# A change to a kernel

A Trainium2 kernel in raw Bass. Each change is traced through the code before it is run; then its result is given, and at the end why.

## The inputs

From the reference program:

~~~python
kernel_name = 'mk_vit_tower_d2_tok_img768_r4_90d567'
~~~

The reference program's inputs, by name, type and shape:

~~~text
x: float32 [64, 3, 224, 224]
L0_tok_W: float32 [192, 768]
L0_tok_b: float32 [192]
L0_tok_class_token: float32 [1, 192]
L0_tok_pos_embed: float32 [197, 192]
L0_attn_proj_w: float32 [192, 192]
L0_attn_proj_b: float32 [192]
L0_ffn_w_fc: float32 [768, 192]
L0_ffn_b_fc: float32 [768]
L0_ffn_w_proj: float32 [192, 768]
L0_ffn_b_proj: float32 [192]
L0_ffn_alpha_e: float32 [3]
L0_ffn_alpha_r: float32 [3]
L1_attn_W_qkv: float32 [192, 2304]
L1_attn_W_0: float32 [768, 192]
L1_ffn_w1: float32 [768, 192]
L1_ffn_b1: float32 [768]
L1_ffn_alpha_w1: float32 [768]
L1_ffn_alpha_a1: float32 [192]
L1_ffn_w2: float32 [192, 768]
L1_ffn_b2: float32 [192]
L1_ffn_alpha_w2: float32 [192]
L1_ffn_alpha_a2: float32 [768]
~~~

## The kernel

This version passes the check below. Parts that the changes do not touch are left out, as marked.

~~~python
from contextlib import ExitStack
import numpy as np
import concourse.bass as bass
from concourse import mybir
F32 = mybir.dt.float32
F16 = mybir.dt.float16
BF16 = mybir.dt.bfloat16
I32 = mybir.dt.int32
ALU = mybir.AluOpType
ACT = mybir.ActivationFunctionType
AX = mybir.AxisListType
P = 128
D = 192
KH = 96
LO = D - P
PATCH_K = 6
SEQ = 197
TAIL = SEQ - P
ROWS = (P, TAIL)
COLS = (slice(0, P), slice(P, SEQ))
# ... lines 21 to 25 left out
NQ = 64
NK = SEQ - NQ
NK1 = P - NQ
# ... lines 29 to 33 left out
PARTS = ((0, 0), (0, 1), (1, 0))
FIRST = P - TAIL
REST = TAIL - FIRST
# ... lines 37 to 42 stand in the diff
        def sb(name, shape, dt=F32):
            return ctx.enter_context(nc.sbuf_tensor(name, shape, dt))
        S = {
            "h": sb("h", [P, n_img, 2, D]),
            "stats": sb("stats", [P, n_img * 2, 6]),
            "mean": sb("mean", [P, n_img * 2]),
            "moments": sb("moments", [P, n_img * 2, 2]),
            "shift": sb("shift", [P, n_img * 2]),
            "growth": sb("growth", [P, n_img * 2]),
            "rstd": sb("rstd", [P, n_img * 2]),
            "ident": sb("ident", [P, P]),
            "ident16": sb("ident16", [P, P], F16),
            "ident_b": sb("ident_b", [P, P], BF16),
            "pw": sb("pw", [P, 2, 3, D], F16),
            "pb": sb("pb", [P, D]),
# ... lines 58 to 61 left out
            "wqkv": sb("wqkv", [P, 2, 2, 3 * HID], F16),
            "wo": sb("wo", [P, 2, HC, D], F16),
# ... lines 64 to 99 left out
def stage_tools(nc, ctx):
    def sb(name, shape, dt=F32):
        return ctx.enter_context(nc.sbuf_tensor(name, shape, dt))
    def ps(name, shape, dt=F32):
        return ctx.enter_context(nc.psum_tensor(name, shape, dt))
    def sem(name):
        return ctx.enter_context(nc.semaphore(name))
    return sb, ps, sem
def ahead(s):
    return s.count("'") - s.count("^")
def later(value):
    return not (isinstance(value, int) and value <= 0)
def rounds(eng, order, count, step, after=None, first=1):
    after = after or {}
    shifts = [ahead(s) for s in order]
    tails = [k - ahead(s) for s in order for k in after.get(s.strip("'^"), {})]
    def round_of(i, like):
        for s in order:
            if 0 <= like + ahead(s) < count:
                step(s.strip("'^"), i + ahead(s), like + ahead(s))
            if isinstance(i, int):
                extra = after.get(s.strip("'^"), {}).get(i + ahead(s))
                if extra:
                    extra()
    start = max([first - min(shifts)] + [k + 1 for k in tails])
    turns = (count - max(shifts) - start) // 2
    turns = turns if turns >= 2 else 0
    for i in range(-max(shifts), start):
        round_of(i, i)
    if turns:
        with eng.Fori(0, turns) as u:
            for k in range(2):
                round_of(2 * u + start + k, start + k)
    for i in range(start + 2 * turns, count - min(shifts)):
        round_of(i, i)
def embed_attend(nc, A, S, n_img):
    h, RAW_FROM, RAW_SIZE = S["h"], 50, 13 * 2 * D
    count = n_img // 2
    SP = SEQ + 1
    SCALE = float(16) ** -0.5
    LAST_NORM = 15
    PIECES = PATCH_K // 2
# ... lines 142 to 148 stand in the diff
        sb, ps, sem = stage_tools(nc, ctx)
        if n_img * 2 * D >= RAW_FROM * 2 * D + RAW_SIZE:
            flat = h[:].rearrange("p i c d -> p (i c d)")
            free, front = flat[:, RAW_FROM * 2 * D:], flat[:, 10 * 2 * D:RAW_FROM * 2 * D]
        else:
            free, front = sb("raw_weights", [P, RAW_SIZE])[:], sb("raw_tokens", [P, 4 * 2 * D])[:]
# ... lines 155 to 166 left out
        a_a1 = raw(P, D)
        a_a2 = raw(P, HID)
        c1b = raw(P, D)
# ... lines 170 to 175 stand in the diff
        below = sb("below", [P, 2, 3])
        EDGES = sorted({r * e for r in RATIO_CHOICES for e in EMBED_CHOICES})
        SPANS = [slice(lo, hi) for lo, hi in zip([0] + EDGES, EDGES)]
# ... lines 179 to 184 left out
        moments, growth, shift = S["moments"], S["growth"], S["shift"]
        ones = sb("ones", [P, P], F16)
        pb_high = sb("pb_high", [P, D], F16)
# ... lines 188 to 195 stand in the diff
        pr = [sb(f"pr{b}", [P, NK]) for b in range(2)]
        prs = [sb(f"prs{b}", [P, 2, NK], F16) for b in range(2)]
        pt = [sb(f"pt{b}", [P, 2, 2 * P], F16) for b in range(2)]
        o = [sb(f"o{b}", [P, 3, 2, NQ], F16) for b in range(2)]
# ... lines 200 to 205 left out
        tokens = [ps(f"tokens{m}", [P, 512]) for m in range(2)]
        bank_x = [ps(f"bank_x{part}", [KH, 2, 2, 256], F16) for part in range(2)]
        bank_s = ps("bank_s", [P, 512])
# ... lines 209 to 218 stand in the diff
        root_step_done = sem("a_root_step_done")
        (constants, aggregated, xn_made, xn_hi, xn_split, turned_x, xt_taken, scored, max_found, max_made, exp_made, sum_inverted, pr_hi, pr_split,
         turned_p, pt_done, mixed, o_hi, o_split, projected, h_done) = map(sem, (
             "a_constants", "a_aggregated", "a_xn_made", "a_xn_hi", "a_xn_split", "a_turned_x", "a_xt_taken", "a_scored", "a_max_found", "a_max_made",
             "a_exp_made", "a_sum_inverted", "a_pr_hi", "a_pr_split", "a_turned_p", "a_pt_done", "a_mixed", "a_o_hi", "a_o_split",
             "a_projected", "a_h_done"))
# ... lines 225 to 230 stand in the diff
        def own(m):
            return slice(m * NQ, (m + 1) * NQ)
        with nc.Block() as block:
            @block.sync
            def _(sp):
                def load(s, p, like):
                    b = like % 2
# ... lines 238 to 244 stand in the diff
                def load_quantised():
                    for dst, src in quantised_loads:
# ... lines 247 to 258 stand in the diff
                last.then_inc(constants, 1)
                pool.wait_ge(constants, 1)
                def job(s, p, like):
                    b, kind = like % 2, s[0]
                    if kind == "l":
# ... lines 264 to 271 stand in the diff
                        return
                    moment = lambda k: mv[:, :, :, k].rearrange("p b j -> p (b j)")
                    both = bass.ds(4 * (p - 1), 8)
                    if n == 1:
                        pool.wait_ge(aggregated, p + 1)
                        last = g.tensor_tensor(var[:], moment(1), eps[:], ALU.add)
                    else:
                        pool.wait_ge(root_step_done, LAST_NORM * (p - 1) + 2 * n - 2)
                    if n == 2:
                        g.tensor_tensor(halved[:], var[:], minus_half[:], ALU.mult)
                        for k in range(2):
                            g.tensor_tensor(moments[:, both, k], zero[:], moment(k), ALU.add)
# ... lines 284 to 304 left out
            def _(act):
                def copy(dst, src):
                    return nc.scalar.activation(dst, src, ACT.Copy)
                def high_fc(k):
                    def make():
                        act.wait_ge(masked, 1)
                        for n, span in enumerate(SPANS):
                            last = nc.scalar.activation(S["fc"][:, 0, k, span], r_fc[:, k, span], ACT.Copy, scale=coef[:, k, n:n + 1])
                        last.then_inc(weights_hi, 1)
                    return make
                def high_fp():
                    act.wait_ge(masked, 2)
                    copy(S["fp"][:, 0], r_fp[:]).then_inc(weights_hi, 1)
                def job(s, p, like):
                    b, kind = like % 2, s[0]
# ... lines 320 to 328 stand in the diff
                            act.wait_ge(xn_split, p - 1)
                        for m in range(2):
                            for c in range(2):
# ... lines 332 to 335 left out
                    elif kind == "x":
                        act.wait_ge(xn_made, p + 1)
                        if later(p - 1):
# ... lines 339 to 349 left out
                    elif kind == "e":
# ... lines 351 to 357 left out
                        if later(p - 1):
                            act.wait_ge(turned_p, p - 1)
                        copy(prs[b][:, 0, :], pr[b][:]).then_inc(pr_hi, 1)
                    elif kind == "g":
                        act.wait_ge(mixed, p + 1)
                        act.wait_ge(sum_inverted, p + 1)
                        if later(p - 1):
                            act.wait_ge(projected, p - 1)
                        for m in range(2):
                            last = nc.scalar.activation(o[b][own(m), :, m], bank_o[own(m), 0:D].rearrange("p (r j) -> p j r", j=3), ACT.Copy,
                                                        scale=rinv[b][own(m), 0:1])
# ... lines 369 to 378 stand in the diff
                t = nc.tensor
                spare = tokens[0][:, 0:2 * D].rearrange("p (k d) -> p k d", k=2)
                last_steps = {("t", 4): 12, ("s", 3): 14, ("t", 3): 10, ("s", 2): 5, ("t", 2): 10, ("s", 1): 5, ("t", 1): 10, ("j", 1): 10}
                def work(n):
                    keep_working(t, n, spare, tok_w[:, 0, 0, 0:P], tok_w[:, 0, 0:2, :])
                def job(s, p, like):
                    b, kind = like % 2, s[0]
                    if isinstance(p, int) and (kind, count - p) in last_steps:
                        pe.wait_ge(taken[0], count)
                        work(last_steps[kind, count - p])
                    if kind == "E":
                        m = int(s[1])
# ... lines 391 to 408 stand in the diff
                        if later(p):
                            pe.wait_ge(xt_taken, p)
                        else:
                            pe.wait_ge(early_hi, 1)
                        for part in range(2):
                            for m in range(2):
                                for c in range(2):
                                    for k in range(2):
                                        last = t.transpose(bank_x[part][:, k, m, COLS[c]], xs[b][0:ROWS[c], part, m, c, k * KH:(k + 1) * KH],
# ... lines 418 to 450 left out
                    elif kind == "j":
                        pe.wait_ge(o_split, p + 1)
                        if later(p):
                            pe.wait_ge(h_done, p)
                        else:
                            pe.wait_ge(pb_split, 1)
                        t.matmul(bank_r[:, 0:D], ones[:], pb_two[:], start=True, stop=False)
                        for j in range(3):
                            for part in range(2):
                                last = t.matmul(bank_r[:, 0:D], o[b][:, j].rearrange("p m r -> p (m r)"), S["pw"][:, part, j, :],
# ... lines 461 to 466 stand in the diff
            def _(dve):
                done = [0]
                v = nc.vector
                def then(ins):
                    done[0] += 1
                    ins.then_inc(step, 1)
                    dve.wait_ge(step, done[0])
                def coefficients():
                    dve.wait_ge(masks_loaded, 16 * len(mask_loads))
                    for j, r in enumerate(RATIO_CHOICES):
                        for i, e in enumerate(EMBED_CHOICES):
# ... lines 478 to 492 left out
                    last.then_inc(masked, 1)
# ... lines 494 to 511 left out
                def mask_fp():
# ... lines 513 to 516 left out
                    last.then_inc(masked, 1)
# ... lines 518 to 523 left out
                def low_fc(k):
                    def make():
                        dve.wait_ge(weights_hi, k + 1)
# ... lines 527 to 531 left out
                def low_fp():
                    dve.wait_ge(weights_hi, 3)
                    then(v.tensor_tensor(S["fp"][:, 1], r_fp[:], S["fp"][:, 0], ALU.subtract))
                def means():
                    dve.wait_ge(quantised_loaded, 16 * len(quantised_loads))
# ... lines 537 to 540 left out
                    then(v.tensor_scalar(m2[:], m2[:], 1.0 / HID, None, ALU.mult))
                    then(v.reciprocal(S["inv_a2"][:], m2[:]))
                def job(s, p, like):
# ... lines 544 to 555 stand in the diff
                        last.then_inc(counted[n], 1)
                    elif kind == "r":
                        for m in range(2):
                            dve.wait_ge(counted[m], p + 1)
                        if later(p - b):
# ... lines 561 to 580 left out
                    elif kind == "p":
                        dve.wait_ge(pr_hi, p + 1)
                        v.tensor_tensor(prs[b][:, 1, :], pr[b][:], prs[b][:, 0, :], ALU.subtract).then_inc(pr_split, 1)
# ... lines 584 to 600 left out
                    elif kind == "s":
                        dve.wait_ge(h_done, p + 1)
                        v.memset(gate[:, 3:4], 0.0)
                        for m in range(2):
                            v.bn_stats(S["stats"][0:NQ, 2 * (2 * p + m), :], h[0:NQ, 2 * p + m, 0, :])
# ... lines 606 to 608 left out
                v.memset(ones[:], 1.0)
                v.memset(part[:], 0.0)
                v.memset(c1b[:], 0.0)
# ... lines 612 to 617 stand in the diff
                then(v.tensor_copy(pb_high[:], S["pb"][:]))
                then(v.tensor_tensor(pb_rest[:], S["pb"][:], pb_high[:], ALU.subtract))
                then(v.tensor_scalar(pb_row[:], pb_high[:], S["ident"][:, 0:1], None, ALU.mult))
                v.scalar_tensor_tensor(out=pb_two[:], in0=pb_rest[:], scalar=S["ident"][:, 1:2], in1=pb_row[:], op0=ALU.mult, op1=ALU.add)\
# ... lines 622 to 627 stand in the diff
def norm_tables(nc, sb, sem, S, tag, keys=False):
    n = S["mean"].shape[1]
    tmp = [sb(f"{tag}_tmp{k}", [P, n])[:] for k in range(3)] if keys else [S["shift"][:], S["growth"][:], S["moments"][:, :, 0]]
    step, root_ready = sem(f"{tag}_step"), sem(f"{tag}_root_ready")
# ... lines 632 to 635 left out
    def vector(dve):
        done = [0]
        def then(ins):
            done[0] += 1
            ins.then_inc(step, 1)
            dve.wait_ge(step, done[0])
# ... lines 642 to 645 left out
        then(v.scalar_tensor_tensor(out=tmp[0], in0=tmp[0], scalar=half / 2, in1=tmp[0], op0=ALU.mult, op1=ALU.mult))
# ... lines 647 to 663 left out
    def scalar(act):
        act.wait_ge(step, VARIANCE)
# ... lines 666 to 684 left out
def mlp_0(nc, A, S, n_img):
    h, hl, mean, rstd = S["h"], left_tokens(S), S["mean"], S["rstd"]
    count = n_img // 2
# ... lines 688 to 691 left out
    DVE_ORDER = "n' w0 w1 w2 w3 w4 w5 x' f^".split()
    with ExitStack() as ctx:
        sb, ps, sem = stage_tools(nc, ctx)
# ... lines 695 to 711 left out
        (keys_added, xn_made, turned, xt_hi, xt_split, fc_made, gelu_made, hid_hi, hid_split, made_y, bias_added, h_done) = map(sem, (
            "m_keys_added", "m_xn_made", "m_turned", "m_xt_hi", "m_xt_split", "m_fc_made", "m_gelu_made", "m_hid_hi", "m_hid_split", "m_made_y",
            "m_bias_added", "m_h_done"))
        (quantised_loaded, qkv_loaded, wo_loaded, step, keys_scaled, weights_hi, quantised_done, qkv_done) = map(sem, (
            "m_quantised_loaded", "m_qkv_loaded", "m_wo_loaded", "m_step", "m_keys_scaled", "m_weights_hi", "m_quantised_done", "m_qkv_done"))
        norm_v, norm_s = norm_tables(nc, sb, sem, S, "n1", keys=True)
        quantised_loads = [(r_w1, A["w1"]), (a_w1, A["alpha_w1_rows"]), (a_w1c, A["alpha_w1_cols"]), (r_w2, A["w2"]), (a_w2, A["alpha_w2"])]
        with nc.Block() as block:
            @block.sync
            def _(sp):
                for dst, src in quantised_loads:
                    sp.dma_start(dst, src).then_inc(quantised_loaded, 16)
                for p in range(count):
                    if p == 16:
                        sp.wait_ge(quantised_done, 1)
                        for k in range(2):
                            sp.dma_start(r_qkv[:, k], A["wqkv"][:, k]).then_inc(qkv_loaded, 16)
                    if p == 22:
                        sp.wait_ge(qkv_done, 1)
                        sp.dma_start(r_wo, A["wo"]).then_inc(wo_loaded, 16)
                    m, row = divmod(p, LEFT_PAIRS)
                    sp.wait_ge(h_done, p + 1)
                    sp.dma_start(h[TAIL:P, 2 * p, 1, :], h[0:FIRST, 2 * p + 1, 1, :]).then_inc(S["moved"], 16)
                    sp.dma_start(hl[row * REST:(row + 1) * REST, m, :], h[FIRST:TAIL, 2 * p + 1, 1, :]).then_inc(S["moved"], 16)
            @block.vector
            def _(dve):
                v = nc.vector
                done = [0]
                def then(ins):
                    done[0] += 1
                    ins.then_inc(step, 1)
                    dve.wait_ge(step, done[0])
                def scales():
                    dve.wait_ge(quantised_loaded, 16 * len(quantised_loads))
# ... lines 746 to 788 left out
                def low_wo():
                    dve.wait_ge(weights_hi, 5)
                    then(v.tensor_tensor(S["wo"][:, 1], r_wo[:], S["wo"][:, 0], ALU.subtract))
                def low_qkv(n):
                    k, part = n // 2, slice((n % 2) * QKV_PART, (n % 2 + 1) * QKV_PART)
                    def make():
                        dve.wait_ge(weights_hi, 1 + n)
                        then(v.tensor_tensor(S["wqkv"][:, 1, k, part], r_qkv[:, k, part], S["wqkv"][:, 0, k, part], ALU.subtract))
# ... lines 797 to 799 left out
                def job(s, p, like):
# ... lines 801 to 809 left out
                    elif kind == "x":
                        dve.wait_ge(xt_hi, p + 1)
                        v.tensor_tensor(xt[b][:, 2, :], bank_x[0][:, 0:PAIR], xt[b][:, 0, :], ALU.subtract)
                        v.tensor_tensor(xt[b][LO:P, 1, :], bank_x[1][LO:P, 0:PAIR], xt[b][LO:P, 1, :], ALU.subtract).then_inc(xt_split, 1)
                    elif kind == "w":
                        f = int(s[1])
                        dve.wait_ge(hid_hi, HC * p + f + 1)
                        v.tensor_tensor(hid[b][:, 1, f, :], act_out[(2 * b + f) % 4][:], hid[b][:, 0, f, :], ALU.subtract).then_inc(hid_split, 1)
# ... lines 818 to 846 left out
            def _(act):
                def copy(dst, src):
                    return nc.scalar.activation(dst, src, ACT.Copy)
# ... lines 850 to 855 left out
                def high_qkv(n):
                    k, part = n // 2, slice((n % 2) * QKV_PART, (n % 2 + 1) * QKV_PART)
                    def make():
                        act.wait_ge(keys_scaled, k + 1)
                        copy(S["wqkv"][:, 0, k, part], r_qkv[:, k, part]).then_inc(weights_hi, 1)
                    return make
                def high_wo():
                    act.wait_ge(wo_loaded, 16)
                    copy(S["wo"][:, 0], r_wo).then_inc(weights_hi, 1)
                def job(s, p, like):
# ... lines 866 to 884 left out
                    else:
                        f = int(s[1])
                        act.wait_ge(gelu_made, HC * p + f + 1)
                        copy(hid[b][:, 0, f, :], act_out[(2 * b + f) % 4][:]).then_inc(hid_hi, 1)
# ... lines 889 to 891 left out
            def _(pe):
# ... lines 893 to 895 left out
                def job(s, p, like):
                    b = like % 2
                    if s == "T":
# ... lines 899 to 903 left out
                        for m in range(2):
                            for c in range(2):
                                lo, x = m * SEQ + c * P, xn[b][0:ROWS[c], m, c, :]
# ... lines 907 to 921 left out
                    else:
# ... lines 923 to 925 left out
                        for m in range(2):
                            for c in range(2):
                                lo = m * SEQ + c * P
# ... lines 929 to 935 left out
def attention_1(nc, S, n_img):
# ... lines 937 to 939 left out
    FLIP_ROWS = (P, TAIL + 11)
# ... lines 941 to 945 left out
    DVE_ORDER = ("m5^ v2 n' r4^ w^^ r5^ q5 m0 v3 x' l4^ r0 m1 q0' o0^ q1' m2 r1 q2' "
                 "m3 q3' o1^ v0' r2 m4 r3 v1' q4' o2^").split()
    POOL_ORDER = ("p3^ p4^ l3^ p5^ k^^ p0 l5^ l0 p1 p2 l1 l2").split()
    JOBS = [s for s in PE_ORDER if s[0] in "xqvw"]
# ... lines 950 to 956 left out
    def job_before(s, i):
        at = JOBS.index(s) - 2
# ... lines 959 to 965 left out
    def later(value):
        return not (isinstance(value, int) and value <= 0)
    with ExitStack() as ctx:
        sb, ps, sem = stage_tools(nc, ctx)
# ... lines 970 to 989 left out
        flipped = [sem(f"b_flipped{r}") for r in range(3)]
        low_by_v, low_by_p = sem("b_low_by_v"), sem("b_low_by_p")
        ready = sem("b_ready")
        max_made = [sem(f"b_max_made{c}") for c in range(2)]
        freed = [sem(f"b_freed{c}") for c in range(2)]
        (xn_made, xt_hi, xt_split, qk_hi, qk_split, v_hi, v_split, inverted, prob_made,
         high_made, mixed, ot_hi, ot_split, filled, cleared, x_ready, q_ready, v_ready, w_ready, h_updated) = map(sem, (
# ... lines 997 to 1002 left out
        left_taken, left_gathered, left_ready, left_added = map(sem, (
            "b_left_taken", "b_left_gathered", "b_left_ready", "b_left_added"))
        norm_v, norm_s = norm_tables(nc, sb, sem, S, "n2")
        def own(odd):
            return slice(odd * SEQ, (odd + 1) * SEQ)
        def at(c, odd):
# ... lines 1009 to 1017 left out
        def made(s, img):
# ... lines 1019 to 1023 left out
        def run(eng, order, step):
# ... lines 1025 to 1029 left out
            first, end = max(2, 1 - min(shifts)), n_img - max(shifts)
# ... lines 1031 to 1041 left out
        with nc.Block() as block:
            @block.tensor
            def _(pe):
# ... lines 1045 to 1055 left out
                def step(s, kind, n, img, like, odd):
# ... lines 1057 to 1066 left out
                    if isinstance(img, int) and img == n_img - 1 and (kind, n) in last_left:
                        m = last_left[kind, n]
                        pe.wait_ge(qk_split, PAIRS * n_img)
# ... lines 1070 to 1072 left out
                    if kind == "x":
                        pe.wait_ge(xn_made, img + 1)
                        for c in range(2):
                            x, one, lo = xn[0:ROWS[c], c, :], S["ident"][0:ROWS[c], 0:ROWS[c]], at(c, odd)
# ... lines 1077 to 1104 left out
                    elif kind == "m":
# ... lines 1106 to 1110 left out
                        b, lo = (odd + n // 2) % 2, (n % 2) * SEQ
# ... lines 1112 to 1132 left out
                for c in range(2):
                    pe.wait_ge(freed[c], PAIRS * n_img)
# ... lines 1135 to 1138 left out
            def _(act):
                norm_s(act)
                def copy(dst, src):
                    return nc.scalar.activation(dst, src, ACT.Copy)
                def step(s, kind, n, img, like, odd):
                    if kind in "xqv":
                        k = job_bank(kind, n)
                        act.wait_ge(*made(s, img))
                    if kind == "x":
# ... lines 1148 to 1150 left out
                        copy(xt[:, 0:2], banks[:, k, 0:2 * SEQ].rearrange("p (h t) -> p h t", h=2)).then_inc(xt_hi, 1)
# ... lines 1152 to 1156 left out
                    elif kind == "v":
# ... lines 1158 to 1160 left out
                        copy(val[odd][0:ROWS[c], 0, c, col:col + VH], banks[0:ROWS[c], k, 0:VH]).then_inc(v_hi, 1)
# ... lines 1162 to 1177 left out
                    elif kind == "h":
# ... lines 1179 to 1181 left out
                        copy(halves[n % 3][:, :, 0, :, 0:SEQ], pr[n % 3][:]).then_inc(high_made, 1)
                    elif kind == "o":
# ... lines 1184 to 1188 left out
                        copy(ot[:, 0, 2 * n:2 * n + 2, own(odd)], bank_o[:, (odd + n) % 2, 0:2 * SEQ].rearrange("p (f t) -> p f t", f=2)).then_inc(ot_hi, 1)
# ... lines 1190 to 1197 left out
            def _(dve):
# ... lines 1199 to 1206 left out
                def step(s, kind, n, img, like, odd):
# ... lines 1208 to 1219 left out
                    elif kind == "q":
                        dve.wait_ge(qk_hi, PAIRS * img + n + 1)
                        v.scalar_tensor_tensor(out=qk[:, n, 1], in0=banks[:, k, 0:2 * SEQ].rearrange("p (g t) -> p g t", g=2), scalar=QK_SCALE,
                                               in1=qk[:, n, 0], op0=ALU.mult, op1=ALU.subtract).then_inc(qk_split, 1)
# ... lines 1224 to 1243 left out
                    elif kind == "o":
                        dve.wait_ge(ot_hi, 3 * img + n + 1)
                        low(ot[:, 1, 2 * n:2 * n + 2, own(odd)], bank_o[:, (odd + n) % 2, 0:2 * SEQ].rearrange("p (f t) -> p f t", f=2),
                            ot[:, 0, 2 * n:2 * n + 2, own(odd)]).then_inc(ot_split, 1)
                    elif kind == "w":
# ... lines 1249 to 1253 left out
                        dve.wait_ge(*made(s, img))
# ... lines 1255 to 1261 left out
                def add_left(m, y):
                    x = hl[0:rows_left[m], m, :]
                    dve.wait_ge(left_ready, m + 1)
                    v.tensor_tensor(x, y[0:rows_left[m]], x, ALU.add).then_inc(left_added, 1)
# ... lines 1266 to 1270 left out
            def _(sp):
                def step(n, img, odd):
                    for c in range(2):
                        sp.wait_ge(*low_made(img, n, c))
                        if later(PAIRS * img + n - 3):
                            sp.wait_ge(mixed, PAIRS * img + n - 3)
                        at, rows = c * P, FLIP_ROWS[c]
# ... lines 1278 to 1283 left out
            def _(pool):
# ... lines 1285 to 1292 left out
                def step(s, kind, n, img, like, odd):
                    if kind == "l":
                        pool.wait_ge(high_made, PAIRS * img + n + 1)
                        for c in range(2):
                            nc.gpsimd.tensor_tensor(halves[n % 3][0:ROWS[c], c, 1, :, 0:SEQ], pr[n % 3][0:ROWS[c], c],
                                                    halves[n % 3][0:ROWS[c], c, 0, :, 0:SEQ], ALU.subtract).then_inc(low_by_p, 1)
# ... lines 1299 to 1314 left out
def mlp_1(nc, S, out, n_img):
# ... lines 1316 to 1323 left out
    count = len(groups)
    def rows(tile):
        return rows_left[tile[1]] if tile[0] == "left" else P
    def column(tile):
        return 4 * tile[1] + 3 if tile[0] == "left" else 4 * tile[0] + tile[1]
    def tokens(tile):
# ... lines 1330 to 1347 left out
    with ExitStack() as ctx:
        sb, ps, sem = stage_tools(nc, ctx)
# ... lines 1350 to 1359 left out
        stored = [sem(f"z_stored{b}") for b in range(2)]
        (xn_made, quantised, turned, xt_done, fc_made, gelu_made, clipped, done_by_s, done_by_p, made_y, scaled, h_done, scaled_rstd) = map(sem, (
            "z_xn_made", "z_quantised", "z_turned", "z_xt_done", "z_fc_made", "z_gelu_made", "z_clipped", "z_done_by_s", "z_done_by_p",
            "z_made_y", "z_scaled", "z_h_done", "z_scaled_rstd"))
        norm_v, norm_s = norm_tables(nc, sb, sem, S, "n3")
# ... lines 1365 to 1377 left out
        with nc.Block() as block:
# ... lines 1379 to 1418 left out
            def _(pool):
                slots = h[:].rearrange("p i c d -> p (i c) d")
                def add_stream(g):
                    b = g % 2
                    pool.wait_ge(scaled, g + 1)
                    for lo, hi, r in halves(g):
                        x, at = res[b][0:r, lo:hi, :], [column(tile) for tile in groups[g][lo:hi]]
# ... lines 1426 to 1431 left out
                def round_chunk(f):
                    def make(g):
# ... lines 1434 to 1437 left out
                        nc.gpsimd.tensor_scalar(hid[g % 2][:, f, 0:n], act_out[(HC * g + f) % 4][:, 0:n], S["inv_a2"][:, 0:1],
                                                ROUND + float(LOW_BITS), ALU.mult, ALU.add).then_inc(done_by_p, 1)
# ... lines 1440 to 1442 left out
            def _(sp):
                def store(g):
                    b = g % 2
                    sp.wait_ge(h_done, g + 1)
                    for k, tile in enumerate(groups[g]):
                        for i, lo, hi, row in pieces(tile):
                            if g == count - 1 and k % 2:
                                continue
                            sp.dma_start(out[i, lo:hi, :], res[b][row:row + hi - lo, k, :]).then_inc(stored[b], 16)
                in_turn([(store, 0)])
                for g in (count - 2, count - 1):
                    sp.wait_ge(stored[g % 2], stores(g))
            @block.scalar
            def _(act):
# ... lines 1457 to 1481 left out
                act.wait_ge(h_done, count)
                for k in (1, 3):
                    for i, lo, hi, row in pieces(groups[last][k]):
                        act.dma_start(out[i, lo:hi, :], res[last % 2][row:row + hi - lo, k, :]).then_inc(stored[last % 2], 16)
            @block.tensor
            def _(pe):
# ... lines 1488 to 1490 left out
                def turn_x(g):
# ... lines 1492 to 1496 left out
                    for k in range(2):
                        for m, tile in enumerate(groups[g]):
                            lo, r = starts(g)[m], rows(tile)
# ... lines 1500 to 1513 left out
                def down(g):
# ... lines 1515 to 1518 left out
                    for m, tile in enumerate(groups[g]):
                        lo, r = starts(g)[m], rows(tile)
# ... lines 1521 to 1527 left out
def laid_out(inp):
    import numpy as np
    f = {k: np.asarray(v) for k, v in inp.items()}
    x = f["x"]
    n = x.shape[0]
    npat = 14
    def halves(a):
        return a.reshape(2, KH, -1).transpose(1, 0, 2)
    def stacks(a):
        return np.stack([a[0:P], np.concatenate([a[P:D], a[P:D]])], axis=1)
    def chunks(a):
        return a.reshape(HC, P, -1).transpose(1, 0, 2)
    def rows(a, m=P):
# ... lines 1541 to 1550 stand in the diff
        "proj_w": f["L0_attn_proj_w"].T.reshape(3, NQ, D).transpose(1, 0, 2),
        "proj_b": rows(f["L0_attn_proj_b"]),
        "fc": stacks(f["L0_ffn_w_fc"].T),
        "fc_b": f["L0_ffn_b_fc"].reshape(HC, P).T,
# ... lines 1555 to 1559 left out
        "identity": np.eye(P, dtype=np.float32),
        "wqkv": stacks(np.concatenate([qk, qkv[:, 2].reshape(D, HID)], axis=1)),
# ... lines 1562 to 1572 left out
def kernel(**inputs):
# ... lines 1574 to 1577 left out
    arrays, A = {}, {}
    for name, a in laid_out(inputs).items():
        a = np.ascontiguousarray(a)
        arrays[f"in_{name}"] = a
        A[name] = nc.dram_tensor(f"in_{name}", a.shape, mybir.dt.from_np(a.dtype), kind="ExternalInput").ap()
# ... lines 1583 to 1587 left out
~~~

## The check

Each version is built for the chip and then run in the instruction-level simulator with its race detector on. The run must end, and the outputs must be finite and agree with the reference within bounds. A version can fail by a data race, a semaphore race, a deadlock, NaN or inf, wrong values, a read of memory that it has not written, or a refusal by the build. The simulator fills memory that was never written with NaN and refuses most reads of bytes that still belong to an earlier tile. The race detector takes semaphore waits and drains, with what follows from them, as order. Queue order serves between TensorE's matmuls and transposes, except in the row-tile case below; on another engine it does not order a compute instruction's write after an earlier compute instruction's read, whatever the distance. It also counts as data races, when nothing orders them, two engines on one PSUM bank and 32-partition quadrant, reads included; two matmuls from different row tiles of one tiling mode into one bank and quadrant; and two Pool instructions in which different Q7 cores both read or both write the same 16 partitions, the cores being counted from each operand's start partition. A wait on an engine's compute instruction covers its earlier compute instructions. Most reads of SBUF or PSUM bytes last written under another tensor's name are refused, padding included.

## Change 1, to the kernel above

~~~diff
--- before.py
+++ after.py
@@ -37,6 +37,9 @@
 LEFT_PAIRS = P // REST
 EMBED_CHOICES = (96, 144, 192)
 RATIO_CHOICES = (2, 3, 4)
+LATE = SEQ - P - NQ
+MAIN = SEQ - LATE
+LATE_IMAGES = P // LATE
 def build(nc, A, out):
     n_img = A["x"].shape[0]
     with ExitStack() as ctx:
@@ -142,7 +145,7 @@
     ROOT_GUESS = 1597463007.0
     PE_ORDER = ("E1 t^^^^ x^^^ j^^^^^ m^^^^ E0' s^^^").split()
     ACT_ORDER = ("h1 n^^^ k^^^^ x^^^ h0' e^^^^ g^^^^^").split()
-    DVE_ORDER = ("b1^ r^ i^^^^^ s^^^^^^^ f^^^^^^ m^^^^ x^^^ a0 p^^^^ b0 o^^^^^ t^^^^ a1").split()
+    DVE_ORDER = ("b0^ b1^ r^ i^^^^^ s^^^^^^^ f^^^^^^ m^^^^ x^^^ a0 p^^^^ o^^^^^ t^^^^ a1").split()
     POOL_ORDER = ("l00 l01 l02 l10 l11 q1^ q2^ q3^ q4^ q5^ l12 q6^ q7^ q8^ q9^ q10^ "
                  "q11^ q12^ q13^ q14^ q15^").split()
     with ExitStack() as ctx:
@@ -170,6 +173,16 @@
         r_pw = raw(P, 3, D)
         r_tok = front[:, 0:PATCH_K * D].rearrange("p (k d) -> p k d", k=PATCH_K)
         cls_b = front[:, PATCH_K * D:(PATCH_K + 2) * D].rearrange("p (c d) -> p c d", c=2)
+        late = n_img * LATE
+        late_tiles = [LATE * len(range(k, min(k + LATE_IMAGES, n_img))) for k in range(0, n_img, LATE_IMAGES)]
+        assert len(late_tiles) <= 4
+        at = (PATCH_K + 2) * D
+        r_late = front[:, at:at + PATCH_K * late].rearrange("p (k t) -> p k t", k=PATCH_K)
+        at += PATCH_K * late
+        late_parts = front[:, at:at + PATCH_K * late].bitcast(F16).rearrange("p (a k t) -> p a k t", a=2, k=PATCH_K)
+        at += PATCH_K * late
+        late_pos, late_cls = (front[0:LATE * LATE_IMAGES, at + k * D:at + (k + 1) * D] for k in range(2))
+        late_res = S["wo"][:].rearrange("p a f d -> p (a f d)")[:, 0:2 * D * len(late_tiles)].bitcast(F32).rearrange("p (n d) -> p n d", d=D)
         tok_w = sb("tok_w", [P, 2, PATCH_K, D], F16)
         posb = sb("posb", [P, 2, D])
         alpha = sb("alpha", [P, 6])
@@ -188,8 +201,10 @@
         pb_rest = raw(P, D)
         pb_row = raw(P, D)
         pb_two = sb("pb_two", [P, D], F16)
-        patches = [sb(f"patches{q}", [P, PATCH_K, SEQ]) for q in range(4)]
-        parts = [sb(f"parts{m}", [P, 2, PATCH_K, SEQ + 1], F16) for m in range(2)]
+        patches = [sb(f"patches{q}", [P, PATCH_K, MAIN]) for q in range(4)]
+        size = 4 * PATCH_K * MAIN
+        parts = [S["wqkv"][:].rearrange("p a b n -> p (a b n)")[:, 0:size].rearrange("p (a k t) -> p a k t", a=2, k=PATCH_K),
+                 sb("parts1", [P, 2, PATCH_K, 2 * MAIN], F16)]
         xn = [sb(f"xn{b}", [P, 2, 2, D]) for b in range(2)]
         xs = [sb(f"xs{b}", [P, 2, 2, 2, D], F16) for b in range(2)]
         xt = [sb(f"xt{b}", [KH, 2, 2, 2, SP], F16) for b in range(2)]
@@ -209,10 +224,12 @@
         bank_p = ps("bank_p", [P, 2, 512], F16)
         bank_o = ps("bank_o", [P, 512])
         bank_r = ps("bank_r", [P, 512])
-        (tok_loaded, masks_loaded, quantised_loaded, step, tok_hi, early_hi, tok_split, pb_split, masked, weights_hi,
-         zeroed) = map(sem, (
+        (tok_loaded, masks_loaded, quantised_loaded, step, tok_hi, early_hi, tok_split, pb_split, masked, weights_hi) = map(sem, (
              "w_tok_loaded", "w_masks_loaded", "w_quantised_loaded", "w_step", "w_tok_hi", "w_early_hi", "w_tok_split",
-             "w_pb_split", "w_masked", "w_weights_hi", "t_zeroed"))
+             "w_pb_split", "w_masked", "w_weights_hi"))
+        (late_loaded, late_hi, late_split, late_made, late_added) = map(sem, (
+            "t_late_loaded", "t_late_hi", "t_late_split", "t_late_made", "t_late_added"))
+        late_moved = [sem(f"t_late_moved{b}") for b in range(2)]
         loaded = [sem(f"t_loaded{q}") for q in range(4)]
         patch_hi, patch_split, made, taken, counted = ([sem(f"t_{name}{m}") for m in range(2)] for name in (
             "patch_hi", "patch_split", "made", "taken", "counted"))
@@ -225,6 +242,7 @@
         tok_loads = [(r_tok, A["tok_w"]), (posb[:, 0, :], A["pos"][0:P, :]), (posb[0:TAIL, 1, :], A["pos"][P:SEQ, :]),
                      (cls_b[:, 0, :], A["cls_bias"][0:P, :]), (cls_b[0:TAIL, 1, :], A["cls_bias"][P:SEQ, :]),
                      (S["ident"][:], A["identity"]), (r_pw[0:NQ], A["proj_w"]), (r_pw[NQ:P], A["proj_w"]), (S["pb"][:], A["proj_b"])]
+        late_loads = [(r_late, A["x_late"]), (late_pos, A["pos_late"]), (late_cls, A["cls_late"])]
         mask_loads = [(alpha[:, 0:3], A["alpha_e"]), (alpha[:, 3:6], A["alpha_r"]), (below[:], A["below"]),
                       (r_fc[:], A["fc"]), (r_fp[:], A["fproj"]), (S["fc_bias"][:], A["fc_b"]), (S["fp_bias"][:], A["fproj_b"])]
         quantised_loads = [(a_a1[:], A["alpha_a1"]), (a_a2[:], A["alpha_a2"]), (S["q1_bias"][:], A["b1"]), (S["q2_bias"][:], A["b2"])]
@@ -238,7 +256,14 @@
                     for m in range(2):
                         if later(p - 1):
                             sp.wait_ge(patch_split[m], PIECES * (p - 1))
-                        sp.dma_start(patches[2 * b + m][:, :, 1:SEQ], A["x"][2 * p + m]).then_inc(loaded[2 * b + m], 16)
+                        sp.dma_start(patches[2 * b + m][:], A["x"][2 * p + m]).then_inc(loaded[2 * b + m], 16)
+                    if p == 0:
+                        sp.wait_ge(late_added, 1)
+                    if p > 1:
+                        sp.wait_ge(counted[0], p - 1)
+                    for i in (2 * p, 2 * p + 1):
+                        row = LATE * (i % LATE_IMAGES)
+                        sp.dma_start(h[NQ:NQ + LATE, i, 1, :], late_res[row:row + LATE, i // LATE_IMAGES, :]).then_inc(late_moved[b], 16)
                 def load_masks():
                     for dst, src in mask_loads:
                         sp.dma_start(dst, src).then_inc(masks_loaded, 16)
@@ -247,12 +272,11 @@
                         sp.dma_start(dst, src).then_inc(quantised_loaded, 16)
                 for dst, src in tok_loads:
                     sp.dma_start(dst, src).then_inc(tok_loaded, 16)
-                rounds(sp, ["d"], count, load, {"d": {1: load_masks, 3: load_quantised}}, first=3)
+                for dst, src in late_loads:
+                    sp.dma_start(dst, src).then_inc(late_loaded, 16)
+                rounds(sp, ["d"], count, load, {"d": {1: load_masks, 3: load_quantised}}, first=count)
             @block.gpsimd
             def _(pool):
-                for q in range(4):
-                    last = nc.gpsimd.memset(patches[q][:, :, 0:1], 0.0)
-                last.then_inc(zeroed, 1)
                 g = nc.gpsimd
                 for tile, value in ((zero, 0.0), (eps, EPS), (minus_half, -0.5), (three_halves, 1.5), (unit, 1.0)):
                     last = g.memset(tile[:], value)
@@ -264,8 +288,8 @@
                         m, piece = int(s[1]), int(s[2])
                         if piece == 0:
                             pool.wait_ge(patch_hi[m], p + 1)
-                        x, k = parts[m], slice(2 * piece, 2 * piece + 2)
-                        g.tensor_tensor(x[:, 1, k, 0:SEQ], patches[2 * b + m][:, k], x[:, 0, k, 0:SEQ], ALU.subtract).then_inc(patch_split[m], 1)
+                        x, k = parts[b][:, :, :, m * MAIN:(m + 1) * MAIN], slice(2 * piece, 2 * piece + 2)
+                        g.tensor_tensor(x[:, 1, k], patches[2 * b + m][:, k], x[:, 0, k], ALU.subtract).then_inc(patch_split[m], 1)
                         return
                     n = int(s[1:])
                     if b == 0:
@@ -320,9 +344,9 @@
                     if kind == "h":
                         m = int(s[1])
                         act.wait_ge(loaded[2 * b + m], 8 * p + 16 - 8 * b)
-                        if later(p):
-                            act.wait_ge(made[m], p)
-                        copy(parts[m][:, 0, :, 0:SEQ], patches[2 * b + m][:]).then_inc(patch_hi[m], 1)
+                        if later(p - 1):
+                            act.wait_ge(made[1], p - 1)
+                        copy(parts[b][:, 0, :, m * MAIN:(m + 1) * MAIN], patches[2 * b + m][:]).then_inc(patch_hi[m], 1)
                     elif kind == "n":
                         act.wait_ge(root_step_done, LAST_NORM * (p + 2 - b))
                         if later(p - 1):
@@ -369,10 +393,11 @@
                         last.then_inc(o_hi, 1)
                 act.wait_ge(tok_loaded, 16 * len(tok_loads))
                 copy(tok_w[:, 0], r_tok).then_inc(tok_hi, 1)
+                act.wait_ge(late_loaded, 16 * len(late_loads))
+                copy(late_parts[:, 0], r_late).then_inc(late_hi, 1)
                 copy(S["pw"][:, 0], r_pw[:])
                 copy(S["ident16"][:], S["ident"][:])
                 copy(S["ident_b"][:], S["ident"][:]).then_inc(early_hi, 1)
-                act.wait_ge(zeroed, 1)
                 rounds(act, ACT_ORDER, count, job, {"h1": {3: high_fc(0), 4: high_fc(1), 6: high_fp}}, first=2)
             @block.tensor
             def _(pe):
@@ -391,18 +416,23 @@
                         pe.wait_ge(patch_hi[m], p + 1)
                         if later(p):
                             pe.wait_ge(taken[m], p)
-                        def product(c, k, pa, pb, **flags):
-                            return t.matmul(tokens[m][0:ROWS[c], c * D:(c + 1) * D], parts[m][:, pa, k, COLS[c]], tok_w[:, pb, k, :], **flags)
+                        else:
+                            pe.wait_ge(late_added, 1)
+                        lo = m * 2 * P
+                        def product(k, pa, pb, **flags):
+                            return t.matmul(tokens[m][:, 0:D], parts[b][:, pa, k, lo:lo + P], tok_w[:, pb, k, :], **flags)
                         for k in range(PATCH_K):
                             for pb in range(2):
-                                product(0, k, 0, pb, start=(k == 0 and pb == 0), stop=False)
+                                product(k, 0, pb, start=(k == 0 and pb == 0), stop=False)
                         for k in range(PATCH_K):
                             if k % 2 == 0:
                                 pe.wait_ge(patch_split[m], PIECES * p + k // 2 + 1)
-                            product(0, k, 1, 0, start=False, stop=(k == PATCH_K - 1))
-                        for k in range(PATCH_K):
-                            for n, (pa, pb) in enumerate(PARTS):
-                                last = product(1, k, pa, pb, start=(k == 0 and n == 0), stop=(k == PATCH_K - 1 and n == 2))
+                            last = product(k, 1, 0, start=False, stop=(k == PATCH_K - 1))
+                        if m == 1:
+                            for k in range(PATCH_K):
+                                for n, (pa, pb) in enumerate(PARTS):
+                                    last = t.matmul(tokens[1][:, D:2 * D], parts[b][:, pa, k, P:2 * P], tok_w[:, pb, k, :],
+                                                    start=(k == 0 and n == 0), stop=(k == PATCH_K - 1 and n == 2))
                         last.then_inc(made[m], 1)
                     elif kind == "x":
                         pe.wait_ge(xn_split, p + 1)
@@ -461,6 +491,14 @@
                                                 start=False, stop=(j == 2 and part == 1))
                         last.then_inc(projected, 1)
                 pe.wait_ge(tok_split, 1)
+                pe.wait_ge(late_split, 1)
+                for n, rows in enumerate(late_tiles):
+                    first = LATE * LATE_IMAGES * n
+                    for k in range(PATCH_K):
+                        for j, (pa, pb) in enumerate(PARTS):
+                            last = t.matmul(tokens[n // 2][0:rows, (n % 2) * D:(n % 2 + 1) * D], late_parts[:, pa, k, first:first + rows],
+                                            tok_w[:, pb, k, :], start=(k == 0 and j == 0), stop=(k == PATCH_K - 1 and j == 2))
+                last.then_inc(late_made, 1)
                 rounds(pe, PE_ORDER, count, job, first=2)
                 work(22)
             @block.vector
@@ -544,12 +582,14 @@
                     b, kind, n = like % 2, s[0], int(s[1:]) if s[1:] else 0
                     if kind == "a":
                         dve.wait_ge(made[n], p + 1)
-                        for c in range(2):
-                            last = v.tensor_tensor(h[0:ROWS[c], 2 * p + n, c, :], tokens[n][0:ROWS[c], c * D:(c + 1) * D],
-                                                   posb[0:ROWS[c], c, :], ALU.add)
+                        last = v.tensor_tensor(h[:, 2 * p + n, 0, :], tokens[n][:, 0:D], posb[:, 0, :], ALU.add)
+                        if n == 1:
+                            for m in range(2):
+                                last = v.tensor_tensor(h[0:NQ, 2 * p + m, 1, :], tokens[1][own(m), D:2 * D], posb[0:NQ, 1, :], ALU.add)
                         last.then_inc(taken[n], 1)
                     elif kind == "b":
-                        dve.wait_ge(taken[n], p + 1)
+                        dve.wait_ge(taken[1], p + 1)
+                        dve.wait_ge(late_moved[b], 16 * p + 32 - 16 * b)
                         v.memset(gate[:, n:n + 1], 0.0)
                         for c in range(2):
                             last = v.bn_stats(st[b][0:ROWS[c], 2 * n + c, :], h[0:ROWS[c], 2 * p + n, c, :])
@@ -612,6 +652,9 @@
                 then(v.memset(gc[:], 0.0))
                 dve.wait_ge(tok_hi, 1)
                 v.tensor_tensor(tok_w[:, 1], r_tok, tok_w[:, 0], ALU.subtract).then_inc(tok_split, 1)
+                dve.wait_ge(late_hi, 1)
+                v.tensor_tensor(late_parts[:, 1], r_late, late_parts[:, 0], ALU.subtract).then_inc(late_split, 1)
+                then(v.tensor_tensor(late_pos, late_pos, late_cls, ALU.add))
                 dve.wait_ge(tok_loaded, 16 * len(tok_loads))
                 v.tensor_tensor(posb[:, 0, :], posb[:, 0, :], cls_b[:, 0, :], ALU.add)
                 then(v.tensor_tensor(posb[0:TAIL, 1, :], posb[0:TAIL, 1, :], cls_b[0:TAIL, 1, :], ALU.add))
@@ -622,6 +665,10 @@
                     .then_inc(pb_split, 1)
                 dve.wait_ge(early_hi, 1)
                 then(v.tensor_tensor(S["pw"][:, 1], r_pw[:], S["pw"][:, 0], ALU.subtract))
+                dve.wait_ge(late_made, 1)
+                for n, rows in enumerate(late_tiles):
+                    last = v.tensor_tensor(late_res[0:rows, n, :], tokens[n // 2][0:rows, (n % 2) * D:(n % 2 + 1) * D], late_pos[0:rows], ALU.add)
+                last.then_inc(late_added, 1)
                 units = {1: coefficients, 2: hidden_columns, 3: mask_fc_bias, 4: mask_fp, 5: mask_fp_bias, 6: low_fc(0), 7: low_fc(1),
                          8: low_fp, 9: means}
                 rounds(dve, DVE_ORDER, count, job, {"a1": units}, first=2)
@@ -1541,10 +1588,16 @@
         return np.broadcast_to(a.reshape(1, -1), (m, a.size))
     qkv = f["L1_attn_W_qkv"].reshape(D, DH, 3, HEADS).transpose(0, 2, 3, 1)
     qk = qkv[:, 0:2].reshape(D, 2, PAIRS, P).transpose(0, 2, 1, 3).reshape(D, 2 * HID)
+    patches = x.reshape(n, 3, npat, 2, 8, npat, 16).transpose(0, 4, 6, 1, 3, 2, 5).reshape(n, P, PATCH_K, npat * npat)
+    tokens = np.concatenate([np.zeros((n, P, PATCH_K, 1), np.float32), patches[:, :, :, 0:MAIN - 1]], axis=3)
+    tokens[1::2] = np.roll(tokens[1::2], MAIN - P, axis=3)
     cls_bias = np.concatenate([f["L0_tok_class_token"].reshape(1, D), rows(f["L0_tok_b"], SEQ - 1)], axis=0)
     below = np.array([[[float(q < e) for e in EMBED_CHOICES] for q in (p, P + p % LO)] for p in range(P)], np.float32)
     return {
-        "x": x.reshape(n, 3, npat, 2, 8, npat, 16).transpose(0, 4, 6, 1, 3, 2, 5).reshape(n, P, PATCH_K, npat * npat),
+        "x": tokens,
+        "x_late": patches[:, :, :, MAIN - 1:].transpose(1, 2, 0, 3).reshape(P, PATCH_K, n * LATE),
+        "pos_late": np.tile(f["L0_tok_pos_embed"][MAIN:], (LATE_IMAGES, 1)),
+        "cls_late": rows(f["L0_tok_b"], LATE * LATE_IMAGES),
         "tok_w": f["L0_tok_W"].reshape(D, 3, 2, 8, 16).transpose(3, 4, 1, 2, 0).reshape(P, PATCH_K, D),
         "pos": f["L0_tok_pos_embed"],
         "cls_bias": cls_bias,
~~~

### Trace

1. Diff, in order.
- Constants: LATE = 197−128−64 = 5, MAIN = 192, LATE_IMAGES = 25.
- DVE_ORDER: b0 moves to `b0^`, ahead of `b1^`.
- Views: `r_late`, `late_parts`, `late_pos`, `late_cls` in `front` (bytes of h); `late_res` in S["wo"].
- `patches` shrink to 192 columns; `parts` are now per pair, parts[0] lying in S["wqkv"].
- Semaphores: `zeroed` goes; five late ones and `late_moved[2]` come.
- SP: late loads, whole-tile patch loads, two small DMAs per pair into h[64:69, i, 1].
- Pool: memsets go; the split uses parts[b].
- ACT: `made[1]` ≥ p−1 replaces `made[m]` ≥ p; late copy added; `zeroed` wait removed.
- PE: late prologue in tokens[0..1]; E0 makes 128 rows, E1 makes 128 plus a shared tail.
- DVE: late low part, positions, late_res, new a and b.
- Host: `tokens` rolled for odd images, `x_late`, `pos_late`, `cls_late`.

2. Sizes. The printed orders w0..w5 give HC = 6 and HID = 768. The raw test needs n_img ≥ 63 for the in-h placement. By `n_img = A["x"].shape[0]` and the inputs, n_img is 64, with count = 32. Then late = 320 and late_tiles = [125, 125, 70], three tiles. `front` holds 40·384 = 15360 floats. Offsets: 1536, then r_late to 3456, late_parts to 5376, late_pos and late_cls to 5760. late_res needs 2·192·3 = 1152 halves out of 2304 in wo. parts[0] needs 4608 halves out of 9216 in wqkv. The new buffers are smaller overall: 4·480 bytes less for patches, and 9216 in place of 9504 for parts. Space holds.

3. Is the column layout right? An even image stores tokens 0..191 at 0..191. An odd image is rolled by +64, so token t sits at (t+64) mod 192: tokens 128..191 at 0..63, tokens 0..127 at 64..191. With m·192 added, image 1's tail is at 192..255 and its head at 256..383. `lo = m * 2 * P` gives 0 or 256, which are the two heads. Slice 128..255 holds image 0's tail then image 1's, matching `tokens[1][own(m), D:2 * D]`. The zero column is token 0, receiving cls_bias row 0. Late patches 191..195 are tokens 192..196, which belong at h row 64..68 of c=1. The positions tile as 25 copies of 5 rows, and row = 5·(i%25) in tile i//25 matches columns 125·n. Values agree.

4. Prologue order. ACT waits `late_loaded` ≥ 48, all three loads, and makes late_hi. DVE waits it, makes late_split, then adds late_cls into late_pos under `then`; those two DMAs are covered through ACT's wait. PE waits tok_split and late_split, runs groups n = 0, 1 in tokens[0] and n = 2 in tokens[1]. Could group 1's start damage group 0? The Trainium skill's PSUM page says first_mm clears bits and not data; group 0 is finished by then, so its sums remain. DVE waits late_made, reads both banks, increments late_added. PE's E0(0) and E1(0) take the `else` branch and wait late_added before rewriting those banks, so no bank meets two engines here.

5. Can parts[b] be overwritten early? ACT's h0(p) and h1(p) wait `made[1]` ≥ p−1, meaning E1(p−2) finished. For p = 2 that is 1, E1(0). E0(p−2) precedes E1(p−2) on PE, and E1's shared group reads image 0's columns too, so made[1] is the correct one. Pool's reads of the old high part are covered, since PE waited for patch_split up to 3(p−1) on both m. Pool's low write waits patch_hi, which follows that ACT wait. E1's shared slice needs image 0's low columns 128..191: E0(p) waited pieces 1, 2, 3 earlier on PE. Covered.

6. tokens banks. a0 reads only tokens[0] and increments taken[0]; a1 reads all of tokens[1] and increments taken[1] on its last add. E1(p+1) waits taken[1] ≥ p+1. The closing `work` writes all of tokens[0] after taken[0] ≥ count. The new adds have one PSUM input and one SBUF input; output and posb start at partition 0, PSUM at 0 or 64. There is no second PSUM input and no pair of SBUF inputs to mismatch.

7. late_moved. Each pair adds 32 on its parity. The wait `16 * p + 32 - 16 * b` gives 32, 32, 64, 64 for p = 0..3, and 32·16 = 512 at p = 31. Might pair p+2's increments fill pair p's count? SP waits `counted[0]` ≥ p−1 before issuing pair p's DMAs, so b0(p−2), which waited the full count, has finished. Only two DMAs are pending per semaphore, and both are required.

8. Do these DMAs write h bytes still in use? Images 10..24 carry front. SP waited late_added at p = 0. That DVE increment follows DVE's reads of r_tok, r_late, cls_b and late_pos, PE's via late_made and ACT's via late_hi. Images 50 and up carry raw weights: load(25) waits counted[0] ≥ 24, after b0(23), while the units run by a1(9); low_fp waits weights_hi 3, covering ACT. DVE's own a0(5) write over late_pos is ordered through late_added, PE, made[0]. The raw allocation list is partly left out.

9. b0's readers. It waits taken[1] ≥ p+1, covering both images' tail rows and image 0's head, and late_moved for rows 64..68. It runs in round p+1, after a1(p). counted[0] and counted[1] still precede `r^`. ACT's later reads of h follow through aggregated and root_step_done.

10. Is there a cycle? SP's `first=count` unrolls all of it, so p is always an int for `if p == 0`. load(0) needs late_added, which needs only tok and late loads already issued. load(1) has no counted wait, then masks are issued before load(2), so a1(1)'s coefficients unit is fed. load(2) needs b0(0) in DVE round 1; load(3) needs b0(1) in round 2, then the quantised loads serve unit 9. In the middle, load(p+1) waits behind b0(p−2) at the head of DVE round p−1, whose ACT partners lie in rounds before h0(p+1). Pool's q1(p−1) needs a1(p−1), whose l12(p−1) is already issued. No cycle appears.

11. Removed `zeroed`: its only printed wait goes too; column 0 now comes from the DMA. Pool's `last` is rebound by the constants loop. wqkv and wo are next written in mlp_0 under the same names; the late DMAs reading wo are all waited by b.

12. Weighing: no fault was found. The riskiest new access is the DMA into h[64:69, i, 1] over borrowed bytes; `sp.wait_ge(late_added, 1)` closes the front part and `sp.wait_ge(counted[0], p - 1)` the weights. The residual risk lies in left-out lines. The forecast is a pass.

Verdict before the run: it passes the check (chance of passing: 82 in 100).

### Result

The version passed the check. It also gave the right result on a Trainium2 chip.

## Why change 1 passed

A near version failed with a semaphore race:

~~~text
SemaphoreRace: DVE (I-2452) waits for semaphore $116 t_late_moved >= 32, which can be met by SP (I-67) (incremented it to 16), SP (I-68) (incremented it to 32) and also by SP (I-71) (incremented it to 48), SP (I-72) (incremented it to 64): on hardware the wait may pass after either.
~~~

From that version to this one:

~~~diff
--- before.py
+++ after.py
@@ -228,6 +228,7 @@
              "w_tok_loaded", "w_masks_loaded", "w_quantised_loaded", "w_step", "w_tok_hi", "w_early_hi", "w_tok_split",
              "w_pb_split", "w_masked", "w_weights_hi"))
-        (late_loaded, late_hi, late_split, late_made, late_added, late_moved) = map(sem, (
-            "t_late_loaded", "t_late_hi", "t_late_split", "t_late_made", "t_late_added", "t_late_moved"))
+        (late_loaded, late_hi, late_split, late_made, late_added) = map(sem, (
+            "t_late_loaded", "t_late_hi", "t_late_split", "t_late_made", "t_late_added"))
+        late_moved = [sem(f"t_late_moved{b}") for b in range(2)]
         loaded = [sem(f"t_loaded{q}") for q in range(4)]
         patch_hi, patch_split, made, taken, counted = ([sem(f"t_{name}{m}") for m in range(2)] for name in (
@@ -259,9 +260,9 @@
                     if p == 0:
                         sp.wait_ge(late_added, 1)
-                    if p > 2:
-                        sp.wait_ge(counted[0], p - 2)
+                    if p > 1:
+                        sp.wait_ge(counted[0], p - 1)
                     for i in (2 * p, 2 * p + 1):
                         row = LATE * (i % LATE_IMAGES)
-                        sp.dma_start(h[NQ:NQ + LATE, i, 1, :], late_res[row:row + LATE, i // LATE_IMAGES, :]).then_inc(late_moved, 16)
+                        sp.dma_start(h[NQ:NQ + LATE, i, 1, :], late_res[row:row + LATE, i // LATE_IMAGES, :]).then_inc(late_moved[b], 16)
                 def load_masks():
                     for dst, src in mask_loads:
@@ -589,5 +590,5 @@
                     elif kind == "b":
                         dve.wait_ge(taken[1], p + 1)
-                        dve.wait_ge(late_moved, 32 * (p + 1))
+                        dve.wait_ge(late_moved[b], 16 * p + 32 - 16 * b)
                         v.memset(gate[:, n:n + 1], 0.0)
                         for c in range(2):
~~~

The place that could most easily have broken is the completion count of the small DMAs into `h[NQ:NQ + LATE, i, 1, :]`. Each pair adds 32, and `b0` and `b1` must not read until their own pair has landed.

The near version put every pair on one `late_moved`. Its gate `if p > 2:` / `sp.wait_ge(counted[0], p - 2)` let several pairs be pending. The message shows the wait for 32 met by I-67 and I-68 or by I-71 and I-72. These are likely the DMAs of pairs 0 and 1, since each pair issues two patch DMAs and then two late ones.

This version alternates `late_moved[b]` and waits `16 * p + 32 - 16 * b`: 32, 32, 64, 64 for p = 0 to 3. Alternation alone would leave pairs 0 and 2 sharing a semaphore. `if p > 1:` / `sp.wait_ge(counted[0], p - 1)` holds pair p until `b0` of pair p−2 has passed its full wait, so each later increment on that semaphore is ordered after the two that pair p−2's waits need, even where `b1` has yet to wait.

The deciding rule is in the message and also in the Trainium skill's DMA page: partial completions of a later DMA can fill an earlier one's count, so slots that are in flight together and waited for one by one need separate semaphores. The near version on a chip: not run.

The trace in hindsight. Step 7 decided it: parity semaphores plus `counted[0]` ≥ p−1.

Step 2 is false in "4·480 bytes less for patches": each tile loses 6·5 = 30 floats, 120 bytes, so four lose 480 in all.

Step 8 is false in "a0(5) write over late_pos": `late_pos` starts at float 5376 = 14·384 of `front`, which begins at image 10. It therefore lies in image 24, written by a0(12); a0(5) writes image 10, where `r_tok` lies. The order through `late_added` holds all the same.

Step 8 rested partly on the left-out raw list. The pass settles for the checker that those bytes and the queue order of step 10 cause no fault.

To carry over. When a change adds a stream of DMAs counted by a running semaphore, check for each wait which later DMAs may already be issued on the same semaphore. Where slots are waited for one by one, rotating semaphores also needs a gate on each reuse, such as one that holds the next use until the previous full count has been waited for.
